# A change to a kernel

A Trainium2 kernel in Tile for eight cores. Each change is traced through the code before it is run; then its result is given, and at the end why.

## The inputs

From the reference program:

~~~python
kernel_name = 'mk_recurrent_d1_jaxref_r8_8102f9'
~~~

The reference program's inputs, by name, type and shape, before any split over the cores:

~~~text
L0_attn_x: bfloat16 [8, 1024, 128]
L0_attn_W_qk: bfloat16 [128, 1024]
L0_attn_b_qk: bfloat16 [1024]
L0_attn_W_v: bfloat16 [128, 512]
L0_attn_b_v: bfloat16 [512]
L0_attn_W_out: bfloat16 [512, 128]
L0_attn_b_out: bfloat16 [128]
L0_attn_ln_gamma: bfloat16 [128]
L0_attn_ln_beta: bfloat16 [128]
L0_ffn_Wg: bfloat16 [8, 128]
L0_ffn_W1: bfloat16 [8, 256, 128]
L0_ffn_b1: bfloat16 [8, 256]
L0_ffn_W2: bfloat16 [8, 256, 128]
L0_ffn_b2: bfloat16 [8, 256]
L0_ffn_W3: bfloat16 [8, 128, 256]
L0_ffn_b3: bfloat16 [8, 128]
~~~

## The kernel

This version passes the check below.

~~~python
from concourse import mybir
import concourse.bass as bass
BF = mybir.dt.bfloat16
F32 = mybir.dt.float32
U32 = mybir.dt.uint32
I32 = mybir.dt.int32
AF = mybir.ActivationFunctionType
ALU = mybir.AluOpType
AX = mybir.AxisListType
P = 128
NT = 8
H = 8
NE = 8
CAP = 384
NSLOT = NE * CAP
EPS = 1e-5
SHIFT = 40.0
RS2 = 2 ** -0.5
BURST = 30
def input_shard_spec():
    return {"L0_attn_x": (("core_a", "core_b", "hbm"), None, None)}
def kernel(tc, ins, outs):
    with tc.manual_schedule():
        body(tc, ins, outs)
def body(tc, ins, outs):
    nc = tc.nc
    out = outs[0]
    x = ins["L0_attn_x"]
    V, A, G, T, SP = nc.vector, nc.scalar, nc.gpsimd, nc.tensor, nc.sync
    with tc.sbuf_pool(name="c", bufs=1) as c, tc.sbuf_pool(name="w", bufs=2) as w, \
            tc.tile_pool(name="dr", bufs=1, space=bass.MemoryType.DRAM) as dr, \
            tc.psum_pool(name="ps_s", bufs=2) as ps_s, tc.psum_pool(name="ps_o", bufs=1) as ps_o, \
            tc.psum_pool(name="ps_m", bufs=2) as ps_m:
        def mt(shape, dt, name):
            while len(lag) >= 2:
                lag.pop(0)()
            return ps_m.tile(shape, dt, name=name, tag="m")
        x_sb = c.tile([P, NT, P], BF, name="x_sb")
        xv = x[0, :, :].rearrange("(p t) d -> p t d", p=P)
        SP.dma_start(out=x_sb[:, 0:4, :], in_=xv[:, 0:4, :])
        SP.dma_start(out=x_sb[:, 4:8, :], in_=xv[:, 4:8, :])
        wqk = c.tile([P, 1024], BF, name="wqk")
        SP.dma_start(out=wqk[:], in_=ins["L0_attn_W_qk"][:, :])
        wg_n = c.tile([NE, P], BF, name="wg_n")
        SP.dma_start(out=wg_n[:], in_=ins["L0_ffn_Wg"][:, :])
        bqk = c.tile([4, 256], BF, name="bqk")
        SP.dma_start(out=bqk[:], in_=ins["L0_attn_b_qk"][:].rearrange("(c f) -> c f", c=4))
        wv = c.tile([P, 512], BF, name="wv")
        SP.dma_start(out=wv[:], in_=ins["L0_attn_W_v"][:, :])
        A.preload_act_table(AF.Sqrt)
        ident = c.tile([P, P], BF, name="ident")
        G.memset(ident[:], 0.0)
        G.affine_select(out=ident[:], in_=ident[:], pattern=[[-1, P]], compare_op=ALU.not_equal,
                        fill=1.0, base=0, channel_multiplier=1)
        zer = c.tile([P, 3 * P], BF, name="zer")
        V.memset(zer[:], 0.0)
        epst = c.tile([P, 1], F32, name="epst")
        V.memset(epst[:], EPS)
        xg_d = dr.tile([NSLOT, P], BF, name="xg_d")
        eo_d = dr.tile([NSLOT, P], BF, name="eo_d")
        SP.dma_start(out=xg_d[:, :].rearrange("(p a r) h -> p a (r h)", p=P, a=8),
                     in_=zer[:].unsqueeze(1).to_broadcast([P, 8, 3 * P]))
        w1n = c.tile([P, NE, 2, P], BF, name="w1n")
        SP.dma_start(out=w1n[:], in_=ins["L0_ffn_W1"][:, :, :].rearrange("e (p c) h -> p e c h", c=2))
        w2n = c.tile([P, NE, 2, P], BF, name="w2n")
        SP.dma_start(out=w2n[:], in_=ins["L0_ffn_W2"][:, :, :].rearrange("e (p c) h -> p e c h", c=2))
        b1n = c.tile([NE, 256], BF, name="b1n")
        SP.dma_start(out=b1n[:], in_=ins["L0_ffn_b1"][:, :])
        b2n = c.tile([NE, 256], BF, name="b2n")
        SP.dma_start(out=b2n[:], in_=ins["L0_ffn_b2"][:, :])
        wo = c.tile([P, 4, P], BF, name="wo")
        SP.dma_start(out=wo[:], in_=ins["L0_attn_W_out"][:, :].rearrange("(c p) h -> p c h", p=P))
        w3n = c.tile([P, NE, 256], BF, name="w3n")
        SP.dma_start(out=w3n[:], in_=ins["L0_ffn_W3"][:, :, :].rearrange("e h f -> h e f"))
        bvn = c.tile([4, P], BF, name="bvn")
        SP.dma_start(out=bvn[:], in_=ins["L0_attn_b_v"][:].rearrange("(c f) -> c f", c=4))
        bo = c.tile([1, P], BF, name="bo")
        SP.dma_start(out=bo[:], in_=ins["L0_attn_b_out"][:].rearrange("(o h) -> o h", o=1))
        bet = c.tile([P, P], BF, name="bet")
        SP.dma_start(out=bet[:], in_=ins["L0_attn_ln_beta"][:].rearrange("(o h) -> o h", o=1).broadcast_to([P, P]))
        b3b = c.tile([P, NE * P], BF, name="b3b")
        SP.dma_start(out=b3b[:], in_=ins["L0_ffn_b3"][:, :].rearrange("(o e) h -> o (e h)", o=1).broadcast_to([P, NE * P]))
        gam = c.tile([P, P], BF, name="gam")
        SP.dma_start(out=gam[:], in_=ins["L0_attn_ln_gamma"][:].rearrange("(o h) -> o h", o=1).broadcast_to([P, P]))
        iotaE = c.tile([P, NT, NE], F32, name="iotaE")
        G.iota(iotaE[:], pattern=[[0, NT], [1, NE]], base=0, channel_multiplier=0, allow_small_or_imprecise_dtypes=True)
        eC = c.tile([P, NT, NE], F32, name="eC")
        G.iota(eC[:], pattern=[[0, NT], [CAP, NE]], base=0, channel_multiplier=0, allow_small_or_imprecise_dtypes=True)
        onesP = c.tile([P, P], BF, name="onesP")
        G.memset(onesP[:], 1.0)
        lst = c.tile([P, P], BF, name="lst")
        G.affine_select(out=lst[:], in_=onesP[:], pattern=[[1, P]], compare_op=ALU.is_gt,
                        fill=0.0, base=0, channel_multiplier=-1)
        ones = onesP[0:1, :]
        def rsqrt(y, v, n, iters=2):
            i1 = w.tile([P, n], I32, name="i1")
            V.tensor_scalar(out=i1[:], in0=v[:].bitcast(I32), scalar1=1, scalar2=None, op0=ALU.logical_shift_right)
            V.tensor_scalar(out=y.bitcast(I32), in0=i1[:], scalar1=-1.0, scalar2=1597463007.0, op0=ALU.mult, op1=ALU.add)
            a = w.tile([P, n], F32, name="nwa")
            for _ in range(iters):
                V.tensor_tensor(out=a[:], in0=y, in1=v[:], op=ALU.mult)
                V.scalar_tensor_tensor(out=a[:], in0=a[:], scalar=-0.5, in1=y, op0=ALU.mult, op1=ALU.mult)
                V.scalar_tensor_tensor(out=y, in0=a[:], scalar=1.5, in1=y, op0=ALU.add, op1=ALU.mult)
        st = c.tile([P, NT, 3], F32, name="st")
        rstd = c.tile([P, NT], F32, name="rstd")
        xn = c.tile([P, NT, P], BF, name="xn")
        xnT = c.tile([P, NT * P], BF, name="xnT")
        xT = c.tile([P, NT * P], BF, name="xT")
        def stats(pr):
            V.bn_stats(out=st[:, 2 * pr:2 * pr + 2, :].rearrange("p a b -> p (a b)"),
                       in_=x_sb[:, 2 * pr:2 * pr + 2, :].rearrange("p t d -> p d t"))
        sd = c.tile([P, NT], F32, name="sd")
        def sdev(hf):
            sl = slice(4 * hf, 4 * hf + 4)
            A.activation(out=sd[:, sl], in_=st[:, sl, 2], func=AF.Sqrt, bias=epst[:], scale=1.0 / P)
        def recip(hf):
            sl = slice(4 * hf, 4 * hf + 4)
            V.reciprocal(out=rstd[:, sl], in_=sd[:, sl])
        def warm(n, cols=384):
            ps = ps_s.tile([P, 2, 512], F32, name="s", tag="s")
            for _ in range(n):
                T.matmul(ps[:, 0, 0:cols], zer[:, 0:P], zer[:, 0:cols], start=True, stop=True)
        def norm_x(eng, t):
            eng.tensor_scalar(out=xn[:, t, :], in0=x_sb[:, t, :], scalar1=st[:, t, 1:2], scalar2=rstd[:, t:t + 1],
                              op0=ALU.subtract, op1=ALU.mult)
        lag = []
        hold = [False]
        def evict_later(f):
            if hold[0]:
                lag.append(f)
            else:
                f()
        def flush():
            while lag:
                lag.pop(0)()
        def trans(dst, srcs, name, evict):
            n = len(srcs)
            tp = mt([P, 512], BF, name)
            for i, s in enumerate(srcs):
                T.transpose(tp[:, i * P:(i + 1) * P], s, ident[:])
            evict_later(lambda: V.tensor_copy(out=dst, in_=tp[:, 0:n * P]))
        qT = [c.tile([P, 1024], BF, name=f"qT{i}") for i in range(4)]
        kT = [c.tile([P, 1024], BF, name=f"kT{i}") for i in range(4)]
        vA = c.tile([P, NT, H, 65], BF, name="vA")
        wqk_v = wqk[:].rearrange("p (c f j) -> p c f j", c=4, j=2)
        bqf = c.tile([P, 2, 4], F32, name="bqf")
        def proj(i, j, hf, eng="v"):
            ps = mt([P, 512], F32, "pj")
            T.matmul(ps[:], wqk_v[:, i, :, j], xnT[:, hf * 512:(hf + 1) * 512], start=True, stop=True)
            dst = (qT if j == 0 else kT)[i][:, hf * 512:(hf + 1) * 512]
            evict_later(lambda: V.tensor_scalar(out=dst, in0=ps[:], scalar1=bqf[:, j, i:i + 1], scalar2=None, op0=ALU.add))
        def proj_v(t):
            ps = mt([P, 512], F32, "pv_")
            T.matmul(ps[:], xnT[:, t * P:(t + 1) * P], wv[:], start=True, stop=True)
            evict_later(lambda: V.tensor_copy(out=vA[:, t, :, 0:64], in_=ps[:].rearrange("p (h d) -> p h d", h=H)))
        units = []
        blks = []
        for i in range(4):
            for (t0, nt) in ([(0, 4), (4, 4)] if i < 3 else [(0, 4), (4, 2), (6, 1), (7, 1)]):
                kpu = 4 // nt
                b = len(blks)
                blks.append((i, t0, nt, len(units), 8 // kpu))
                for u in range(8 // kpu):
                    units.append((i, t0, nt, [u * kpu + k for k in range(kpu)], b, u))
        NU = len(units)
        s_tiles, p_tiles = {}, {}
        def S(u):
            i, t0, nt, kts, b, _ = units[u]
            Q = nt * P
            s = ps_s.tile([P, 2, 512], F32, name="s", tag="s")
            for k, kt in enumerate(kts):
                for a in range(2):
                    T.matmul(s[:, a, k * Q:(k + 1) * Q], kT[i][a * 64:(a + 1) * 64, kt * P:(kt + 1) * P],
                             qT[i][a * 64:(a + 1) * 64, t0 * P:(t0 + nt) * P], start=True, stop=True)
            s_tiles[u] = s
        def E(u):
            pt = w.tile([P, 2, 512], BF, name="pt", tag="pt", bufs=14)
            A.activation(out=pt[:], in_=s_tiles.pop(u)[:], func=AF.Exp, scale=0.125, bias=-SHIFT)
            p_tiles[u] = pt
        o_tiles = {}
        oT = [c.tile([P, 1024], BF, name=f"oT{i}") for i in range(4)]
        rcall = c.tile([P, 2, 4, NT], F32, name="rcall")
        def PV(u):
            i, t0, nt, kts, b, k0 = units[u]
            Q = nt * P
            if b not in o_tiles:
                if b == len(blks) - 1:
                    o_tiles[b] = ps_s.tile([P, 2, 512], F32, name="s", tag="s")
                else:
                    o_tiles[b] = ps_o.tile([P, 2, 512], F32, name="o", tag="o")
            o = o_tiles[b]
            one = nt <= 2
            pt = p_tiles.pop(u)
            for k, kt in enumerate(kts):
                for a in range(2):
                    for j in range(nt):
                        off = ((a * nt + j) if one else j) * 65
                        T.matmul(o[:, 0 if one else a, off:off + 65], pt[:, a, k * Q + j * P:k * Q + (j + 1) * P],
                                 vA[:, kt, 2 * i + a, :], start=(kt == 0 and j == 0 and (a == 0 or not one)), stop=(kt == NT - 1 and j == nt - 1 and (a == 1 or not one)))
        on_t = {}
        def onorm(b):
            i, t0, nt, _, _ = blks[b]
            o = o_tiles.pop(b)
            if nt <= 2:
                ov = o[:, 0, 0:2 * nt * 65].rearrange("p (a j d) -> p a j d", a=2, j=nt)
            else:
                ov = o[:, :, 0:nt * 65].rearrange("p a (j d) -> p a j d", j=nt)
            on = w.tile([P, nt, 2, 64], BF, name="on", tag="on")
            rc = rcall[:, :, i, t0:t0 + nt]
            V.reciprocal(out=rc, in_=ov[:, :, :, 64])
            V.tensor_tensor(out=on[:].rearrange("p j a d -> p a j d"), in0=ov[:, :, :, 0:64],
                            in1=rc.unsqueeze(3).to_broadcast([P, 2, nt, 64]), op=ALU.mult)
            on_t[b] = on
        def otrans(b):
            i, t0, nt, _, _ = blks[b]
            on = on_t.pop(b)
            trans(oT[i][:, t0 * P:(t0 + nt) * P], [on[:, j, :, :].rearrange("p a d -> p (a d)") for j in range(nt)], "tpo", "v")
        wgT = c.tile([P, 2 * NE], BF, name="wgT")
        slot = c.tile([P, 2, NT], U32, name="slot")
        w12 = c.tile([P, 2, NT], F32, name="w12")
        posm = c.tile([P, NT, NE], F32, name="posm")
        gt = {}
        def g_wg(part):
            if part == 0:
                gt["sm"] = c.tile([NE, 1], F32, name="wgs")
                V.tensor_reduce(out=gt["sm"][:], in_=wg_n[:], op=ALU.add, axis=AX.X)
            elif part == 1:
                gt["nm"] = c.tile([NE, 1], F32, name="wgm")
                V.tensor_scalar(out=gt["nm"][:], in0=gt["sm"][:], scalar1=1.0 / P, scalar2=None, op0=ALU.mult)
            else:
                nm = gt["nm"]
                hl = c.tile([NE, 2, P], BF, name="wghl")
                V.tensor_scalar(out=hl[:, 0, :], in0=wg_n[:], scalar1=nm[:], scalar2=None, op0=ALU.subtract)
                V.scalar_tensor_tensor(out=hl[:, 1, :], in0=wg_n[:], scalar=nm[:], in1=hl[:, 0, :], op0=ALU.subtract, op1=ALU.subtract)
                gt["hl"] = hl
        def biasT():
            tp = mt([P, 512], BF, "tpg")
            bv = bqk[:].rearrange("c (f j) -> c f j", j=2)
            for j in range(2):
                T.transpose(tp[:, 4 * j:4 * j + 4], bv[:, :, j], ident[0:4, 0:4])
            V.tensor_copy(out=bqf[:], in_=tp[:, 0:8].rearrange("p (j c) -> p j c", j=2))
        def g_wgT():
            tp = mt([P, 512], BF, "tpg")
            for j in range(2):
                T.transpose(tp[:, 8 * j:8 + 8 * j], gt["hl"][:, j, :], ident[0:8, 0:8])
            V.tensor_copy(out=wgT[:], in_=tp[:, 0:16])
        def g_logits():
            lp = mt([P, NT, 2 * NE], F32, "lp")
            for t in range(NT):
                T.matmul(lp[:, t, :], xT[:, t * P:(t + 1) * P], wgT[:], start=True, stop=True)
            lo = c.tile([P, NT, NE], F32, name="lo")
            lg = c.tile([P, NT, NE], F32, name="lg")
            V.tensor_copy(out=lo[:], in_=lp[:, :, NE:2 * NE])
            V.tensor_tensor(out=lg[:], in0=lp[:, :, 0:NE], in1=lo[:], op=ALU.add)
            gt["lg"] = lg
        def g_top():
            m8 = c.tile([P, NT, 8], F32, name="m8")
            for t in range(NT):
                V.max(out=m8[:, t, :], in_=gt["lg"][:, t, :])
            gt["m8"] = m8
        def g_idx():
            i8 = c.tile([P, NT, 8], U32, name="i8")
            gt["i8"] = i8
            for t in range(NT):
                V.max_index(out=i8[:, t, :], in_max=gt["m8"][:, t, :], in_values=gt["lg"][:, t, :])
        def g_mask():
            i8 = gt["i8"]
            idf = c.tile([P, NT, 2], F32, name="idf")
            V.tensor_copy(out=idf[:], in_=i8[:, :, 0:2])
            mk = [c.tile([P, NT, NE], BF, name=f"mk{k}") for k in range(2)]
            for k in range(2):
                V.tensor_tensor(out=mk[k][:], in0=iotaE[:], in1=idf[:, :, k:k + 1].to_broadcast([P, NT, NE]), op=ALU.is_equal)
            M = c.tile([P, NT, NE], BF, name="M")
            V.tensor_tensor(out=M[:], in0=mk[0][:], in1=mk[1][:], op=ALU.add)
            gt["mk"], gt["M"] = mk, M
        def g_pos():
            M = gt["M"]
            pp = mt([P, NT, NE], F32, "pp")
            T.matmul(pp[:, :, :], lst[:], M[:, :, :], start=True, stop=False)
            for dd in range(1, NT):
                T.matmul(pp[:, dd:NT, :], onesP[:], M[:, 0:NT - dd, :], start=False, stop=(dd == NT - 1))
            gt["pp"] = pp
        def g_slot():
            pp, M = gt["pp"], gt["M"]
            V.tensor_tensor(out=posm[:], in0=pp[:], in1=M[:], op=ALU.mult)
            posC = c.tile([P, NT, NE], F32, name="posC")
            V.tensor_tensor(out=posC[:], in0=posm[:], in1=eC[:], op=ALU.add)
            slf = c.tile([P, 2, NT], F32, name="slf")
            for k in range(2):
                ms = c.tile([P, NT, NE], F32, name=f"ms{k}")
                V.tensor_tensor(out=ms[:], in0=posC[:], in1=gt["mk"][k][:], op=ALU.mult)
                V.tensor_reduce(out=slf[:, k, :], in_=ms[:], op=ALU.add, axis=AX.X)
            V.tensor_copy(out=slot[:], in_=slf[:])
        scat = []
        def g_scatter():
            for t in range(NT):
                for k in range(2):
                    ins_ = G.indirect_dma_start(out=xg_d[:, :], out_offset=bass.IndirectOffsetOnAxis(ap=slot[:, k, t:t + 1], axis=0),
                                                in_=xn[:, t, :], in_offset=None, oob_is_err=False)
                    if scat:
                        tc.declare_no_dep(ins_.ins, group="scat", reason="scatters write disjoint rows")
                    ins_ = ins_.ins
                    tc.add_to_no_dep_group("scat", ins_)
                    scat.append(ins_)
        def g_weights():
            d = c.tile([P, NT], F32, name="d")
            th = c.tile([P, NT], F32, name="thw")
            V.tensor_tensor(out=d[:], in0=gt["m8"][:, :, 0], in1=gt["m8"][:, :, 1], op=ALU.subtract)
            V.tensor_tensor(out=d[:], in0=d[:], in1=rstd[:], op=ALU.mult)
            A.activation(out=th[:], in_=d[:], func=AF.Tanh, scale=0.5)
            for k in range(2):
                V.tensor_scalar(out=w12[:, k, :], in0=th[:], scalar1=0.5 - k, scalar2=0.5, op0=ALU.mult, op1=ALU.add)
        w1T = c.tile([P, 16, P], BF, name="w1T")
        w2T = c.tile([P, 16, P], BF, name="w2T")
        w3T = c.tile([P, 16, P], BF, name="w3T")
        bT = c.tile([P, 2, 2, NE], F32, name="bT")
        cst = c.tile([1, P], BF, name="cst")
        w3v = w3n[:].rearrange("h e (p c) -> h e c p", c=2)
        xg = c.tile([P, NE, 3, P], BF, name="xg")
        xgT = c.tile([P, NE, CAP], BF, name="xgT")
        sg, hTs = {}, {}
        def wtrans(which, k):
            dst = (w1T, w2T, w3T)[which]
            srcs = []
            for i in range(4):
                e, fc = divmod(k * 4 + i, 2)
                srcs.append(w3v[:, e, fc, :] if which == 2 else (w1n, w2n)[which][:, e, fc, :])
            trans(dst[:, k * 4:(k + 1) * 4, :].rearrange("p a b -> p (a b)"), srcs, "tpw", "v")
        def consts():
            tp = mt([P, 512], BF, "tpc")
            for k, bn in enumerate((b1n, b2n)):
                bv = bn[:].rearrange("e (f c) -> e f c", c=2)
                for cc in range(2):
                    o = (k * 2 + cc) * 8
                    T.transpose(tp[:, o:o + 8], bv[:, :, cc], ident[0:8, 0:8])
            T.transpose(tp[:, 32:36], bvn[:], ident[0:4, 0:4])
            V.tensor_copy(out=bT[:].rearrange("p k c e -> p (k c e)"), in_=tp[:, 0:32])
            bvb = c.tile([P, 4], BF, name="bvb")
            V.tensor_copy(out=bvb[:], in_=tp[:, 32:36])
            gt["bvb"] = bvb
        def consts2():
            cp = mt([1, P], F32, "cp")
            for i in range(4):
                T.matmul(cp[:], gt["bvb"][:, i:i + 1], wo[:, i, :], start=(i == 0), stop=False)
            T.matmul(cp[:], onesP[0:1, 0:1], bo[:], start=False, stop=True)
            V.tensor_copy(out=cst[:], in_=cp[:])
        def xload():
            for q in range(4):
                ld = SP.dma_start(out=xg[:, 2 * q:2 * q + 2, :, :],
                                  in_=xg_d[2 * q * CAP:(2 * q + 2) * CAP, :].rearrange("(e j p) h -> p e j h", p=P, j=3))
                for si in scat:
                    tc.add_manual_dep(ld.ins, si.name,
                                      mybir.DependencyInfo(mybir.DependencyClass.Sync, mybir.DependencyReason.DATA), reason="all scattered rows")
        def xtrans(e):
            trans(xgT[:, e, :], [xg[:, e, j, :] for j in range(3)], "tpx", "v")
        def silu(e):
            g = ps_s.tile([P, 2, 512], F32, name="s", tag="s")
            sg[e] = w.tile([P, 2, CAP], BF, name="sg", tag="sg", bufs=8)
            for fc in range(2):
                T.matmul(g[:, fc, 0:CAP], w1T[:, 2 * e + fc, :], xgT[:, e, :], start=True, stop=True)
            for fc in range(2):
                A.activation(out=sg[e][:, fc, :], in_=g[:, fc, 0:CAP], func=AF.Silu, bias=bT[:, 0, fc, e:e + 1], scale=1.0)
        def vmul(n):
            e, fc = divmod(n, 2)
            if fc == 0:
                hTs[e] = w.tile([P, 2, CAP], BF, name="hT", tag="hT", bufs=8)
            v = mt([P, CAP], F32, "v")
            T.matmul(v[:], w2T[:, n, :], xgT[:, e, :], start=True, stop=True)
            evict_later(lambda: V.scalar_tensor_tensor(out=hTs[e][:, fc, :], in0=v[:], scalar=bT[:, 1, fc, e:e + 1], in1=sg[e][:, fc, :],
                                                       op0=ALU.add, op1=ALU.mult))
        def eout(e):
            eo = mt([P, 3, P], F32, "eo")
            for j in range(3):
                for fc in range(2):
                    T.matmul(eo[:, j, :], hTs[e][:, fc, j * P:(j + 1) * P], w3T[:, e * 2 + fc, :], start=(fc == 0), stop=(fc == 1))
            eos = w.tile([P, 3, P], BF, name="eos", tag="eos", bufs=3)
            V.tensor_tensor(out=eos[:], in0=eo[:], in1=b3b[:, e * P:(e + 1) * P].unsqueeze(1).to_broadcast([P, 3, P]), op=ALU.add)
            SP.dma_start(out=eo_d[e * CAP:(e + 1) * CAP, :].rearrange("(j p) h -> p j h", p=P), in_=eos[:])
        G2 = c.tile([P, NT, P], F32, name="G2")
        U2 = c.tile([P, NT, P], F32, name="U2")
        bx = c.tile([P, NT, P], F32, name="bx")
        eg = c.tile([P, NT, 2, P], BF, name="eg")
        mo = c.tile([P, NT, P], F32, name="mo")
        def gather():
            for t in range(NT):
                for k in range(2):
                    G.indirect_dma_start(out=eg[:, t, k, :], out_offset=None, in_=eo_d[:, :],
                                         in_offset=bass.IndirectOffsetOnAxis(ap=slot[:, k, t:t + 1], axis=0), oob_is_err=False)
        def comb(t):
            tm = w.tile([P, P], F32, name="tm", tag="tm")
            V.tensor_scalar(out=tm[:], in0=eg[:, t, 0, :], scalar1=w12[:, 0, t:t + 1], scalar2=None, op0=ALU.mult)
            V.scalar_tensor_tensor(out=mo[:, t, :], in0=eg[:, t, 1, :], scalar=w12[:, 1, t:t + 1], in1=tm[:], op0=ALU.mult, op1=ALU.add)
        def gz(t0, nt, eng):
            sl = slice(t0, t0 + nt)
            th = w.tile([P, 4, P], F32, name="th", tag="th")
            z = w.tile([P, 4, P], F32, name="z", tag="z")
            A.activation(out=th[:, 0:nt, :], in_=mo[:, sl, :], func=AF.Tanh, scale=0.5)
            eng.tensor_scalar(out=th[:, 0:nt, :], in0=th[:, 0:nt, :], scalar1=0.5 * RS2, scalar2=0.5 * RS2, op0=ALU.mult, op1=ALU.add)
            eng.tensor_tensor(out=z[:, 0:nt, :], in0=th[:, 0:nt, :], in1=mo[:, sl, :], op=ALU.mult)
            eng.tensor_tensor(out=U2[:, sl, :], in0=z[:, 0:nt, :], in1=bx[:, sl, :], op=ALU.mult)
            V.tensor_tensor(out=G2[:, sl, :], in0=z[:, 0:nt, :], in1=gam[:].unsqueeze(1).to_broadcast([P, nt, P]), op=ALU.mult)
            eng.tensor_tensor(out=U2[:, sl, :], in0=U2[:, sl, :], in1=x_sb[:, sl, :], op=ALU.add)
        y_t = {}
        def ymm(t0, nt, pairs, last):
            if t0 not in y_t:
                y_t[t0] = mt([P, nt, P], F32, "y")
            y = y_t[t0]
            for j in range(nt):
                sl = slice((t0 + j) * P, (t0 + j + 1) * P)
                if 0 in pairs:
                    T.matmul(y[:, j, :], ones, cst[:], start=True, stop=False)
                for i in pairs:
                    T.matmul(y[:, j, :], oT[i][:, sl], wo[:, i, :], start=False, stop=(i == 3))
        def oln(t0, nt):
            y = y_t[t0]
            st2 = c.tile([P, nt, 3], F32, name=f"st2_{t0}")
            rs2 = c.tile([P, nt], F32, name=f"rs2_{t0}")
            ve = c.tile([P, nt], F32, name=f"ve2_{t0}")
            if nt == 1:
                s6 = c.tile([P, 6], F32, name=f"s6_{t0}")
                V.bn_stats(out=s6[:], in_=y[:, 0, :])
                V.bn_aggr(out=st2[:, 0, 1:3], in_=s6[:])
                V.tensor_scalar(out=ve[:], in0=st2[:, :, 2], scalar1=EPS, scalar2=None, op0=ALU.add)
            else:
                for j in range(0, nt, 2):
                    V.bn_stats(out=st2[:, j:j + 2, :].rearrange("p a b -> p (a b)"), in_=y[:, j:j + 2, :].rearrange("p t d -> p d t"))
                V.tensor_scalar(out=ve[:], in0=st2[:, :, 2], scalar1=1.0 / P, scalar2=EPS, op0=ALU.mult, op1=ALU.add)
            rsqrt(rs2[:], ve, nt)
            gt["o", t0] = (st2, rs2)
        def ofin(t0, nt):
            y = y_t.pop(t0)
            st2, rs2 = gt["o", t0]
            res = c.tile([P, nt, P], BF, name=f"res{t0}")
            for j in range(nt):
                tmp = w.tile([P, P], F32, name="tmp", tag="tmp")
                V.scalar_tensor_tensor(out=tmp[:], in0=y[:, j, :], scalar=st2[:, j, 1:2], in1=G2[:, t0 + j, :], op0=ALU.subtract, op1=ALU.mult)
                V.scalar_tensor_tensor(out=res[:, j, :], in0=tmp[:], scalar=rs2[:, j:j + 1], in1=U2[:, t0 + j, :], op0=ALU.mult, op1=ALU.add)
            every = c.tile([P, 8, nt * P], BF, name=f"every{t0}")
            with tc.collective(replica_groups=[list(range(8))], shared_outs=[every[:]], sems=1) as cc:
                (recv,) = cc.sems
                inc = cc.remote_dma_broadcast_einops(every[:], res[:].rearrange("p a b -> p (a b)"), remote_sem=recv, repeat="R p f -> S p R f")
                cc.wait_inc(recv, inc, acquire=[every[:]])
            gt["e", t0] = every
        def ostore(t0, nt):
            SP.dma_start(out=out[:, :, :].rearrange("r (p t) h -> p r (t h)", p=P)[:, :, t0 * P:(t0 + nt) * P], in_=gt["e", t0][:])
        xs = [x_sb[:, t, :] for t in range(NT)]
        xns = [xn[:, t, :] for t in range(NT)]
        warm(5)
        raws = [ps_o.tile([P, 2, 1024], BF, name="o", tag="o"), ps_s.tile([P, 2, 1024], BF, name="s", tag="s")]
        for t in range(4):
            T.transpose(raws[0][:, 0, t * P:(t + 1) * P], xs[t], ident[:])
        stats(0)
        stats(1)
        sdev(0)
        A.activation(out=xT[:, 0:512], in_=raws[0][:, 0, 0:512], func=AF.Copy)
        for t in range(4, 8):
            T.transpose(raws[1][:, 0, (t - 4) * P:(t - 3) * P], xs[t], ident[:])
        warm(5, 256)
        stats(2)
        recip(0)
        stats(3)
        sdev(1)
        A.preload_act_table(AF.Exp)
        A.activation(out=xT[:, 512:1024], in_=raws[1][:, 0, 0:512], func=AF.Copy)
        norm_x(G, 3)
        for t in range(3):
            norm_x(V, t)
        recip(1)
        norm_x(G, 7)
        biasT()
        tpn = mt([P, 512], BF, "tpn")
        for t in range(4):
            T.transpose(tpn[:, t * P:(t + 1) * P], xns[t], ident[:])
        V.tensor_copy(out=xnT[:, 0:512], in_=tpn[:])
        warm(2, 256)
        norm_x(V, 4)
        norm_x(V, 5)
        kq = ps_s.tile([P, 2, 512], F32, name="s", tag="s")
        T.matmul(kq[:, 0, 0:P], wqk_v[:, 0, :, 1], xnT[:, 0:P], start=True, stop=True)
        q0 = mt([P, 512], F32, "pj")
        T.matmul(q0[:, 0:256], wqk_v[:, 0, :, 0], xnT[:, 0:256], start=True, stop=True)
        T.matmul(kq[:, 1, 0:256], wqk_v[:, 0, :, 0], xnT[:, 256:512], start=True, stop=True)
        A.activation(out=kT[0][:, 0:P], in_=kq[:, 0, 0:P], func=AF.Identity, bias=bqf[:, 1, 0:1], scale=1.0)
        A.activation(out=qT[0][:, 256:512], in_=kq[:, 1, 0:256], func=AF.Identity, bias=bqf[:, 0, 0:1], scale=1.0)
        V.tensor_scalar(out=qT[0][:, 0:256], in0=q0[:, 0:256], scalar1=bqf[:, 0, 0:1], scalar2=None, op0=ALU.add)
        kr = mt([P, 384], F32, "pj")
        T.matmul(kr[:], wqk_v[:, 0, :, 1], xnT[:, P:512], start=True, stop=True)
        V.tensor_scalar(out=kT[0][:, P:512], in0=kr[:], scalar1=bqf[:, 1, 0:1], scalar2=None, op0=ALU.add)
        S(0)
        norm_x(V, 6)
        g_wg(0)
        tpn = mt([P, 512], BF, "tpn")
        for t in range(4, 8):
            T.transpose(tpn[:, (t - 4) * P:(t - 3) * P], xns[t], ident[:])
        V.tensor_copy(out=xnT[:, 512:1024], in_=tpn[:])
        G.memset(vA[:, :, :, 64:65], 1.0)
        F = {}
        def at(u, *fs):
            F.setdefault(u, []).extend(fs)
        at(0, lambda: proj(0, 1, 1), lambda: g_wg(1), lambda: g_wg(2))
        at(1, g_wgT, lambda: proj_v(0))
        at(2, g_logits, lambda: proj_v(1))
        at(3, lambda: proj_v(2), g_top, g_idx)
        at(4, lambda: proj_v(3), g_mask, g_pos)
        at(5, lambda: proj(0, 0, 1), g_slot, g_scatter)
        for k in range(4):
            at(6 + k, lambda k=k: proj_v(4 + k))
        at(11, lambda: proj(1, 1, 0))
        at(12, g_weights, consts)
        at(13, lambda: proj(1, 0, 0))
        at(17, lambda: proj(1, 1, 1))
        at(20, lambda: proj(1, 0, 1))
        for n, u in enumerate([12, 14, 15, 16, 18, 19, 21, 22, 23, 24, 25, 26]):
            at(u, lambda n=n: wtrans(n % 3, n // 3))
        at(20, xload)
        at(28, lambda: xtrans(0))
        at(29, lambda: xtrans(1))
        at(30, lambda: xtrans(2))
        def burst():
            done = 0
            for e in range(NE):
                silu(e)
                if e + 3 < NE:
                    xtrans(e + 3)
                for _ in range([0, 1, 1, 2, 2, 2, 2, 2][e]):
                    vmul(done)
                    done += 1
            return done
        def rest(done):
            seq = []
            for e in range(NE):
                while done < 2 * e + 2:
                    seq.append(lambda n=done: vmul(n))
                    done += 1
                seq.append(lambda e=e: eout(e))
            return seq
        at(27, lambda: proj(2, 1, 0))
        at(28, lambda: proj(2, 0, 0))
        at(33, lambda: proj(2, 1, 1))
        at(37, lambda: proj(2, 0, 1))
        at(39, consts2)
        at(40, gather)
        at(31, lambda: G.tensor_tensor(out=bx[:], in0=xn[:], in1=bet[:].unsqueeze(1).to_broadcast([P, NT, P]), op=ALU.add))
        at(43, lambda: proj(3, 1, 0))
        at(45, lambda: proj(3, 0, 0))
        at(48, lambda: proj(3, 1, 1))
        at(50, lambda: proj(3, 0, 1))
        at(49, lambda: comb(0), lambda: comb(1))
        at(51, lambda: comb(2), lambda: comb(3))
        at(52, lambda: gz(0, 4, V))
        at(57, lambda: comb(4), lambda: comb(5))
        at(58, lambda: comb(6), lambda: comb(7))
        at(59, lambda: gz(4, 4, G))
        pvs = {}
        for b, (i, t0, nt, u0, n) in enumerate(blks):
            for k in range(n):
                if b == 0:
                    s_ = [5, 6, 6, 7, 8, 9, 10, 11][k]
                elif b == len(blks) - 1:
                    s_ = u0 + k + 1
                elif b == 1:
                    s_ = [13, 14, 15, 15, 16, 16, 17, 18][k]
                elif b == 2:
                    s_ = [20, 20, 21, 21, 22, 22, 23, 24][k]
                else:
                    s_ = u0 + (2 if k <= 1 else k + 1)
                s_ = max(s_, u0 + k + 1)
                pvs.setdefault(s_, []).append(u0 + k)
            last = s_
            if b < len(blks) - 1:
                at(last, lambda b=b: onorm(b))
                at(last + 1, lambda b=b: otrans(b))
        at(58, lambda: ymm(0, 4, range(4), True), lambda: oln(0, 4))
        at(59, lambda: ofin(0, 4))
        at(62, lambda: ymm(4, 2, range(4), True), lambda: oln(4, 2))
        at(63, lambda: ofin(4, 2), lambda: ostore(0, 4))
        seq = []
        for u in range(NU):
            if u + 1 < NU and u != BURST:
                S(u + 1)
            E(u)
            for v in pvs.get(u, []):
                PV(v)
            hold[0] = u < 58
            flush()
            for f in F.get(u, []):
                f()
            if u == BURST:
                flush()
                hold[0] = False
                done = burst()
                S(u + 1)
                seq = rest(done)
            elif seq:
                for _ in range(1 + u % 2):
                    if seq:
                        seq.pop(0)()
        for u in range(NU, NU + 3):
            for v in pvs.get(u, []):
                PV(v)
            if u == NU:
                onorm(len(blks) - 1)
            for f in F.get(u, []):
                f()
        ymm(6, 1, range(4), True)
        otrans(len(blks) - 1)
        oln(6, 1)
        ofin(6, 1)
        ymm(7, 1, range(4), True)
        oln(7, 1)
        ofin(7, 1)
        ostore(4, 2)
        ostore(6, 1)
        ostore(7, 1)
~~~

## The check

Each version is built for the chip and then run in the instruction-level simulator with its race detector on. The run must end, and the outputs must be finite and agree with the reference within bounds. A version can fail by a data race, a semaphore race, a deadlock, NaN or inf, wrong values, a read of memory that it has not written, or a refusal by the build. The simulator fills memory that was never written with NaN and refuses most reads of bytes that still belong to an earlier tile. Tile gives a tile its slot at its first write; tiles of one tag take their slots in the order in which the code first writes them, while other ready work may be reordered; a deadlock over slots is found when the kernel is built.

## Change 1, to the kernel above

~~~diff
--- before.py
+++ after.py
@@ -16,7 +16,7 @@
 EPS = 1e-5
 SHIFT = 40.0
 RS2 = 2 ** -0.5
-BURST = 30
+BURST = 27
 def input_shard_spec():
     return {"L0_attn_x": (("core_a", "core_b", "hbm"), None, None)}
 def kernel(tc, ins, outs):
@@ -60,18 +60,18 @@
         eo_d = dr.tile([NSLOT, P], BF, name="eo_d")
         SP.dma_start(out=xg_d[:, :].rearrange("(p a r) h -> p a (r h)", p=P, a=8),
                      in_=zer[:].unsqueeze(1).to_broadcast([P, 8, 3 * P]))
-        w1n = c.tile([P, NE, 2, P], BF, name="w1n")
-        SP.dma_start(out=w1n[:], in_=ins["L0_ffn_W1"][:, :, :].rearrange("e (p c) h -> p e c h", c=2))
-        w2n = c.tile([P, NE, 2, P], BF, name="w2n")
-        SP.dma_start(out=w2n[:], in_=ins["L0_ffn_W2"][:, :, :].rearrange("e (p c) h -> p e c h", c=2))
+        w1T = c.tile([P, 1, 2048], BF, name="w1T")
+        w2T = c.tile([P, 1, 2048], BF, name="w2T")
+        w3T = c.tile([P, 2, 1024], BF, name="w3T")
+        SP.dma_start_transpose(out=w1T[:], in_=ins["L0_ffn_W1"][:, :, :].rearrange("e f h -> (e f) h"))
+        SP.dma_start_transpose(out=w2T[:], in_=ins["L0_ffn_W2"][:, :, :].rearrange("e f h -> (e f) h"))
         b1n = c.tile([NE, 256], BF, name="b1n")
         SP.dma_start(out=b1n[:], in_=ins["L0_ffn_b1"][:, :])
         b2n = c.tile([NE, 256], BF, name="b2n")
         SP.dma_start(out=b2n[:], in_=ins["L0_ffn_b2"][:, :])
         wo = c.tile([P, 4, P], BF, name="wo")
         SP.dma_start(out=wo[:], in_=ins["L0_attn_W_out"][:, :].rearrange("(c p) h -> p c h", p=P))
-        w3n = c.tile([P, NE, 256], BF, name="w3n")
-        SP.dma_start(out=w3n[:], in_=ins["L0_ffn_W3"][:, :, :].rearrange("e h f -> h e f"))
+        SP.dma_start_transpose(out=w3T[:], in_=ins["L0_ffn_W3"][:, :, :].rearrange("e h f -> (e h) f"))
         bvn = c.tile([4, P], BF, name="bvn")
         SP.dma_start(out=bvn[:], in_=ins["L0_attn_b_v"][:].rearrange("(c f) -> c f", c=4))
         bo = c.tile([1, P], BF, name="bo")
@@ -117,7 +117,7 @@
             sl = slice(4 * hf, 4 * hf + 4)
             V.reciprocal(out=rstd[:, sl], in_=sd[:, sl])
         def warm(n, cols=384):
-            ps = ps_s.tile([P, 2, 512], F32, name="s", tag="s")
+            ps = ps_o.tile([P, 2, 512], F32, name="o", tag="o") if s_tiles else ps_s.tile([P, 2, 512], F32, name="s", tag="s")
             for _ in range(n):
                 T.matmul(ps[:, 0, 0:cols], zer[:, 0:P], zer[:, 0:cols], start=True, stop=True)
         def norm_x(eng, t):
@@ -310,26 +310,14 @@
             A.activation(out=th[:], in_=d[:], func=AF.Tanh, scale=0.5)
             for k in range(2):
                 V.tensor_scalar(out=w12[:, k, :], in0=th[:], scalar1=0.5 - k, scalar2=0.5, op0=ALU.mult, op1=ALU.add)
-        w1T = c.tile([P, 16, P], BF, name="w1T")
-        w2T = c.tile([P, 16, P], BF, name="w2T")
-        w3T = c.tile([P, 16, P], BF, name="w3T")
         bT = c.tile([P, 2, 2, NE], F32, name="bT")
         cst = c.tile([1, P], BF, name="cst")
-        w3v = w3n[:].rearrange("h e (p c) -> h e c p", c=2)
-        xg = c.tile([P, NE, 3, P], BF, name="xg")
         xgT = c.tile([P, NE, CAP], BF, name="xgT")
         sg, hTs = {}, {}
-        def wtrans(which, k):
-            dst = (w1T, w2T, w3T)[which]
-            srcs = []
-            for i in range(4):
-                e, fc = divmod(k * 4 + i, 2)
-                srcs.append(w3v[:, e, fc, :] if which == 2 else (w1n, w2n)[which][:, e, fc, :])
-            trans(dst[:, k * 4:(k + 1) * 4, :].rearrange("p a b -> p (a b)"), srcs, "tpw", "v")
         def consts():
             tp = mt([P, 512], BF, "tpc")
             for k, bn in enumerate((b1n, b2n)):
-                bv = bn[:].rearrange("e (f c) -> e f c", c=2)
+                bv = bn[:].rearrange("e (c f) -> e f c", c=2)
                 for cc in range(2):
                     o = (k * 2 + cc) * 8
                     T.transpose(tp[:, o:o + 8], bv[:, :, cc], ident[0:8, 0:8])
@@ -346,18 +334,16 @@
             V.tensor_copy(out=cst[:], in_=cp[:])
         def xload():
             for q in range(4):
-                ld = SP.dma_start(out=xg[:, 2 * q:2 * q + 2, :, :],
-                                  in_=xg_d[2 * q * CAP:(2 * q + 2) * CAP, :].rearrange("(e j p) h -> p e j h", p=P, j=3))
+                ld = SP.dma_start_transpose(out=xgT[:, 2 * q:2 * q + 2, :].rearrange("p a b -> p (a b)").unsqueeze(1),
+                                            in_=xg_d[2 * q * CAP:(2 * q + 2) * CAP, :])
                 for si in scat:
                     tc.add_manual_dep(ld.ins, si.name,
                                       mybir.DependencyInfo(mybir.DependencyClass.Sync, mybir.DependencyReason.DATA), reason="all scattered rows")
-        def xtrans(e):
-            trans(xgT[:, e, :], [xg[:, e, j, :] for j in range(3)], "tpx", "v")
         def silu(e):
             g = ps_s.tile([P, 2, 512], F32, name="s", tag="s")
             sg[e] = w.tile([P, 2, CAP], BF, name="sg", tag="sg", bufs=8)
             for fc in range(2):
-                T.matmul(g[:, fc, 0:CAP], w1T[:, 2 * e + fc, :], xgT[:, e, :], start=True, stop=True)
+                T.matmul(g[:, fc, 0:CAP], w1T[:, 0, (2 * e + fc) * P:(2 * e + fc + 1) * P], xgT[:, e, :], start=True, stop=True)
             for fc in range(2):
                 A.activation(out=sg[e][:, fc, :], in_=g[:, fc, 0:CAP], func=AF.Silu, bias=bT[:, 0, fc, e:e + 1], scale=1.0)
         def vmul(n):
@@ -365,14 +351,14 @@
             if fc == 0:
                 hTs[e] = w.tile([P, 2, CAP], BF, name="hT", tag="hT", bufs=8)
             v = mt([P, CAP], F32, "v")
-            T.matmul(v[:], w2T[:, n, :], xgT[:, e, :], start=True, stop=True)
+            T.matmul(v[:], w2T[:, 0, n * P:(n + 1) * P], xgT[:, e, :], start=True, stop=True)
             evict_later(lambda: V.scalar_tensor_tensor(out=hTs[e][:, fc, :], in0=v[:], scalar=bT[:, 1, fc, e:e + 1], in1=sg[e][:, fc, :],
                                                        op0=ALU.add, op1=ALU.mult))
         def eout(e):
             eo = mt([P, 3, P], F32, "eo")
             for j in range(3):
                 for fc in range(2):
-                    T.matmul(eo[:, j, :], hTs[e][:, fc, j * P:(j + 1) * P], w3T[:, e * 2 + fc, :], start=(fc == 0), stop=(fc == 1))
+                    T.matmul(eo[:, j, :], hTs[e][:, fc, j * P:(j + 1) * P], w3T[:, fc, e * P:(e + 1) * P], start=(fc == 0), stop=(fc == 1))
             eos = w.tile([P, 3, P], BF, name="eos", tag="eos", bufs=3)
             V.tensor_tensor(out=eos[:], in0=eo[:], in1=b3b[:, e * P:(e + 1) * P].unsqueeze(1).to_broadcast([P, 3, P]), op=ALU.add)
             SP.dma_start(out=eo_d[e * CAP:(e + 1) * CAP, :].rearrange("(j p) h -> p j h", p=P), in_=eos[:])
@@ -498,30 +484,23 @@
         def at(u, *fs):
             F.setdefault(u, []).extend(fs)
         at(0, lambda: proj(0, 1, 1), lambda: g_wg(1), lambda: g_wg(2))
-        at(1, g_wgT, lambda: proj_v(0))
-        at(2, g_logits, lambda: proj_v(1))
-        at(3, lambda: proj_v(2), g_top, g_idx)
-        at(4, lambda: proj_v(3), g_mask, g_pos)
+        at(1, g_wgT, lambda: warm(3, 256))
+        at(2, g_logits, lambda: proj_v(0))
+        at(3, lambda: warm(3, 256), g_top, g_idx)
+        at(4, lambda: proj_v(1), g_mask, g_pos)
         at(5, lambda: proj(0, 0, 1), g_slot, g_scatter)
-        for k in range(4):
-            at(6 + k, lambda k=k: proj_v(4 + k))
-        at(11, lambda: proj(1, 1, 0))
-        at(12, g_weights, consts)
+        for k in range(6):
+            at(6 + k, lambda k=k: proj_v(2 + k))
+        at(12, lambda: proj(1, 1, 0))
         at(13, lambda: proj(1, 0, 0))
+        at(14, g_weights, consts)
         at(17, lambda: proj(1, 1, 1))
         at(20, lambda: proj(1, 0, 1))
-        for n, u in enumerate([12, 14, 15, 16, 18, 19, 21, 22, 23, 24, 25, 26]):
-            at(u, lambda n=n: wtrans(n % 3, n // 3))
         at(20, xload)
-        at(28, lambda: xtrans(0))
-        at(29, lambda: xtrans(1))
-        at(30, lambda: xtrans(2))
         def burst():
             done = 0
             for e in range(NE):
                 silu(e)
-                if e + 3 < NE:
-                    xtrans(e + 3)
                 for _ in range([0, 1, 1, 2, 2, 2, 2, 2][e]):
                     vmul(done)
                     done += 1
@@ -554,14 +533,11 @@
         pvs = {}
         for b, (i, t0, nt, u0, n) in enumerate(blks):
             for k in range(n):
-                if b == 0:
-                    s_ = [5, 6, 6, 7, 8, 9, 10, 11][k]
+                if b < 4:
+                    s_ = [[6, 7, 8, 9, 10, 11, 12, 13], [15, 15, 16, 16, 17, 18, 19, 20],
+                          [22, 22, 23, 23, 24, 24, 25, 26], [28, 28, 29, 29, 30, 30, 31, 32]][b][k]
                 elif b == len(blks) - 1:
                     s_ = u0 + k + 1
-                elif b == 1:
-                    s_ = [13, 14, 15, 15, 16, 16, 17, 18][k]
-                elif b == 2:
-                    s_ = [20, 20, 21, 21, 22, 22, 23, 24][k]
                 else:
                     s_ = u0 + (2 if k <= 1 else k + 1)
                 s_ = max(s_, u0 + k + 1)
~~~

### Trace

1. Hunks in order.
- `BURST` goes from 30 to 27. It moves the burst in the unit loop and the drain of `seq`.
- `w1n`, `w2n`, `w3n` and their PE transposes give way to three `SP.dma_start_transpose` loads into `w1T` [128,1,2048], `w2T` [128,1,2048] and `w3T` [128,2,1024].
- `warm` takes tag "o" when `s_tiles` is not empty.
- `wtrans`, `xtrans` and `xg` go. The b1/b2 view becomes `"e (c f) -> e f c"`.
- `xload` transposes `xg_d` straight into `xgT`.
- `silu`, `vmul` and `eout` index the new layouts.
- The `at` schedule moves `proj_v`, `proj(1,1,0)`, `g_weights` and `consts`, and adds two `warm(3, 256)`.
- The PV schedule `pvs` changes for blocks 0 to 3.

2. Do the weight layouts agree? W1 as (e f) by h is [2048,128]; its transpose puts f = fc*128+p of expert e at column (2e+fc)*128+p, and `silu` slices `(2 * e + fc) * P`. The bias view now gives f = cc*128+f', the same contiguous halves, where the old one was interleaved. W3 as (e h) by f is [1024,256]; folded to [128,2,1024] it holds f = fc*128+p at column e*128+h, which `w3T[:, fc, e * P:(e + 1) * P]` reads. hT partition p of half fc is the same f, provided that the builder folds 256 columns as 2 by 128, which the printed lines do not show.

3. Are the transposes legal? They are bf16, issued from SP, with SBUF destinations and row counts 2048, 1024 and 768, multiples of 16. The Trainium skill asks for HWDGE, 2-byte data and an SBUF destination, and warns of corruption between two transposing streams. Every transpose here sits on SP, one stream; the scatters and gathers on GpSimd do not transpose. The broadcasts by remote DMA come at u=59 and later in this core's order, after its transposes, and Tile serializes transposes against remote sends.

4. Does `xload` keep the order of rows? Transfer q covers 768 rows, experts 2q and 2q+1; column e*384+r is row r, as the former j-blocks gave. The loop `for si in scat` still adds a dependency on all 16 scatters, which were emitted at u=5, before u=20. Closed.

5. `warm` reads `s_tiles`, bound before the first call. At u=1 and u=3 `S(u + 1)` has filled it, so "o" is taken. Tag "o" held `raws[0]`, read by an earlier ScalarE copy. Block 0 first writes its own "o" tile at u=6, after both. PSUM stays at 4+2+2 banks.

6. Is `vA` written before each PV? `proj_v(0)` is at 2, `proj_v(1)` at 4, and `proj_v(k)` at 4+k for k=2..7; each lagged eviction runs at the next `flush()`. PV of kt=k in block 0 is at 6+k. For k=2: emitted at 6, evicted at 7, read at 8. For k=7: 11, 12, 13. All hold.

7. Do the "o" and "pt" slots hold? Block 0 ends at 13 and block 1 starts at 15; block 1 ends at 20 and block 2 starts at 22; block 2 ends at 26 and block 3 starts at 28; block 3 ends at 32 and block 4 starts at 34. One slot suffices. Live "pt" tiles peak near 8 (at E(15), 16 made and 8 used) of 14.

8. Are q and k ready? `proj(1,1,0)` at 12 and `proj(1,0,0)` at 13 are evicted by 14, and `S(16)` is emitted at 15. `proj(2,1,0)` at 27 is evicted by the `flush()` before `burst()`, and `S(32)` comes at 31. `pp` is written at 4 and read at 5 with one other "m" tile between. Fine.

9. The burst at u=27. The counts `[0, 1, 1, 2, 2, 2, 2, 2]` give done=12 with `hold[0] = False`, so evictions are immediate. `rest(12)` gives seq: 0..5 eout(0..5), 6 vmul(12), 7 vmul(13), 8 eout(6), 9 vmul(14), 10 vmul(15), 11 eout(7).

10. How does the drain fall? From u=28 `hold[0] = u < 58` is True again, and `for _ in range(1 + u % 2)` takes one item on even u, two on odd u.
- 28: item 0. 29: items 1, 2. 30: item 3. 31: items 4, 5. 32: item 6, vmul(12).
- 33: items 7 and 8, vmul(13) and eout(6) in one trip.
- 34: item 9. 35: items 10 and 11, vmul(15) and eout(7) in one trip.

With BURST=30 the drain began at 31: items 0,1; 2; 3,4; 5; 6,7; 8; 9,10; 11. There a `flush()` always stood between vmul(13) and eout(6) and between vmul(15) and eout(7).

11. Does anything force the eviction of vmul(13) before eout(6) at u=33? `F[33]` runs `proj(2, 1, 1)` and `otrans(3)` (block 3 has last=32), so lag holds two entries. vmul(13) calls `mt`, whose `while len(lag) >= 2` pops one; then the vmul eviction is appended: lag is [otrans, vmul13]. eout(6) calls `mt`, which pops otrans and stops at length 1. The vmul13 eviction stays in lag. `T.matmul(eo[:, j, :], hTs[e][:, fc, ...` is then emitted for fc=1 on `hTs[6][:, 1, :]`, whose only writer is that deferred `V.scalar_tensor_tensor`, emitted by the `flush()` at u=34.

12. What do those bytes hold? Tag "hT" has `bufs=8` and there are eight experts, so expert 6 owns a slot of its own, and only half fc=0 was written (vmul(12), flushed at 33). Half fc=1 is memory that nothing wrote. Dependencies follow traced order, so the later write waits for the read rather than the reverse; no schedule repairs it. At u=35 eout(7) meets the same, vmul(15) being last in lag.

13. Could it stall instead? The deferred vmul13 holds one "m" slot and eout(6) takes the other, whose reader was just emitted, so no cycle arises. The read does not stall.

14. Weighing: layouts, PSUM slots and PV order all close. The certain fault is eout(6) reading the unwritten half of `hTs[6]`, since BURST=27 flips the parity of the drain. It is forecast to show first as a read of never-written memory.

Verdict before the run: it reads memory that it has not written, or goes out of bounds (chance of passing: 4 in 100).

### Result

The version read memory that it had not written, or went out of bounds.

~~~text
concourse.bass_interp.WorkerFailure: Worker process crashed during simulation: 1 (exit code 1), 2 (exit code 1), 3 (exit code 1), 4 (exit code 1), 5 (exit code 1), 6 (exit code 1), 7 (exit code 1), 8 (exit code 1)
Worker 1 raised RuntimeError: Attempt to read data for sbuf tensor hT_1075 (id: 137) accessed memory that's uninitialized
(The other workers' errors are in this exception's `raised`, and on stderr.)
~~~

## Trying a fix

Step 11 found this fault: the message's uninitialized sbuf tensor `hT_1075` is an `hTs` tile, by the trace the one `eout(6)` reads. `eout` relies on an intervening `flush()`, and `BURST = 27` removed it. A `flush()` inside `eout` also covers `eout(7)` under any drain parity.

~~~diff
--- before.py
+++ after.py
@@ -356,4 +356,5 @@
                                                        op0=ALU.add, op1=ALU.mult))
         def eout(e):
+            flush()
             eo = mt([P, 3, P], F32, "eo")
             for j in range(3):
~~~

Every deferred write of `hTs` is now emitted before the matmuls that read it, at u=33 and at u=35. Evictions keep their order and only move earlier, before `eo` takes an "m" slot, so no slot cycle arises. The remaining risk is a fault that the crash hid: the fold of the transposed `w3T`, or the transposing DMAs beside remote traffic from other cores. The layouts and the PV schedule recount well, so a pass is likely. Chance of passing: 85 in 100.

The patched version passed the check.

The run confirms that the patched version passes; it was not run on a chip. The `flush()` cures the fault: each deferred writer of `hTs` is emitted before `eout` reads it. It gives up some of the lag, since other evictions waiting at an `eout`, such as that of `proj(2, 0, 0)` at `eout(0)` in u=28, are emitted earlier too. All of change 1 stays. The run tested no hunk of the change alone.

## Why change 1 failed

A deferred writer must be emitted before its reader, because dependencies follow traced order. The rule comes from the code. Before the change, the parity of the drain put a `flush()` between the units of each pair, at u=35/36 and u=37/38. A chip would be harmed too (not run): TensorE would multiply whatever stale bytes lie there, spoiling the outputs of experts 6 and 7.

The trace in hindsight. The forecast was right, by the true cause. Step 11 decided it; steps 9 and 10 gave the drain order, and both recount as written. Step 2 rested on an unprinted fold of 256 columns and step 3 on the serialization of transposes by the builder. The patched version differs from the failing one by one `flush()`, so the check accepts that fold and those transposing DMAs in the simulator, which settles nothing about the chip. The message does not say which expert's tile it was. The repeat at u=35, named in step 12, goes with the same `flush()`.

To carry over. When a change shifts where a queue of units with deferred evictions starts to drain, replay the trips and check that each eviction is emitted before the instruction that reads its result; a limit on the length of `lag` alone does not ensure it.
